# A change to a kernel

A Trainium2 kernel in raw Bass. Each change is traced through the code before it is run; then its result is given, and at the end why.

## The inputs

From the reference program:

~~~python
kernel_name = 'mk_macaron_d1_jaxref_r8_d8ef2b'
_drawn_inputs = setup_inputs
def setup_inputs(seed: int=0):
    np.random.seed(seed)
    _w = jnp.asarray
    def _L0_attn_setup():
        import jax, jax.numpy as jnp
        import numpy as np
        D_MODEL = 128
        N_HEADS = 16
        D_HEAD = D_MODEL // N_HEADS
        BATCH = 2
        SEQ = 256
        key = jax.random.key(seed)
        ks = jax.random.split(key, 5)
        s = 1.0 / np.sqrt(D_MODEL)
        return {'x': jax.random.normal(ks[0], (BATCH, SEQ, D_MODEL), dtype=jnp.float32), 'W_qkv': jax.random.normal(ks[1], (3 * D_MODEL, D_MODEL), dtype=jnp.float32) * s, 'b_qkv': jax.random.normal(ks[2], (3 * D_MODEL,), dtype=jnp.float32) * 0.01, 'W_out': jax.random.normal(ks[3], (D_MODEL, D_MODEL), dtype=jnp.float32) * s, 'b_out': jax.random.normal(ks[4], (D_MODEL,), dtype=jnp.float32) * 0.01}
    _L0_attn_in = _L0_attn_setup()
    def _L0_ffn_setup():
        import jax, jax.numpy as jnp
        import numpy as np
        B, S, D = (2, 256, 128)
        H, E, P, K = (8, 8, 128, 2)
        SCALE = 1.0 / np.sqrt(P)
        def _get_sel_gate(x, w, route_scale):
            logits = jnp.einsum('bsd,ed->bse', x, w).astype(jnp.float32)
            raw = logits.reshape(x.shape[0], x.shape[1], H, E)
            probs = jax.nn.sigmoid(raw)
            vals, idx = jax.lax.top_k(probs, K)
            vals = vals / jnp.clip(vals.sum(-1, keepdims=True), 1e-09)
            vals = vals * route_scale
            gate = (jax.nn.one_hot(idx, E, dtype=vals.dtype) * vals[..., None]).sum(-2)
            return gate
        key = jax.random.key(seed)
        ks = jax.random.split(key, 8)
        std = 1.0 / np.sqrt(D)
        return {'x': jax.random.normal(ks[0], (B, S, D), jnp.float32), 'q_w': jax.random.normal(ks[1], (H * P, D), jnp.float32) * std, 'k_w': jax.random.normal(ks[2], (H * P, D), jnp.float32) * std, 'v_w': jax.random.normal(ks[3], (H * E, D, P), jnp.float32) * std, 'o_w': jax.random.normal(ks[4], (H * E, P, D), jnp.float32) * (1.0 / np.sqrt(H * P)), 'sel_v_w': jax.random.normal(ks[5], (H * E, D), jnp.float32) * std, 'sel_o_w': jax.random.normal(ks[6], (H * E, D), jnp.float32) * std, 'route_scale': jnp.ones((1,), jnp.float32)}
    _L0_ffn_in = _L0_ffn_setup()
    _d = {'L0_attn_x': _L0_attn_in['x'], 'L0_attn_W_qkv': _L0_attn_in['W_qkv'], 'L0_attn_b_qkv': _L0_attn_in['b_qkv'], 'L0_attn_W_out': _L0_attn_in['W_out'], 'L0_attn_b_out': _L0_attn_in['b_out'], 'L0_ffn_q_w': _L0_ffn_in['q_w'], 'L0_ffn_k_w': _L0_ffn_in['k_w'], 'L0_ffn_v_w': _L0_ffn_in['v_w'], 'L0_ffn_o_w': _L0_ffn_in['o_w'], 'L0_ffn_sel_v_w': _L0_ffn_in['sel_v_w'], 'L0_ffn_sel_o_w': _L0_ffn_in['sel_o_w'], 'L0_ffn_route_scale': _L0_ffn_in['route_scale']}
    _x0 = _d['L0_attn_x']
    _d['L0_attn_x'] = jax.random.normal(jax.random.fold_in(jax.random.key(seed), 1), (4, 512, 128), dtype=_x0.dtype)
    del _x0
    return _d
def setup_inputs(seed=0):
    import zlib
    import numpy as np
    out = dict(_drawn_inputs(seed))
    spreads = {}
    factors = {'L0_attn_b_qkv': 5.929, 'L0_attn_b_out': 5.428}
    for name, (base, spread) in spreads.items():
        noise = np.random.default_rng([zlib.crc32(name.encode()), seed]).standard_normal(out[name].shape)
        drawn = base * np.exp(spread * noise) if base else spread * noise
        out[name] = jnp.asarray(drawn.astype(out[name].dtype))
    for name, factor in factors.items():
        out[name] = (out[name] * factor).astype(out[name].dtype)
    return out
~~~

## The kernel

This version passes the check below. Parts that the changes do not touch are left out, as marked.

~~~python
from contextlib import ExitStack
import numpy as np
import concourse.bass as bass
from concourse import mybir
F32 = mybir.dt.float32
F32R = mybir.dt.float32r
BF16 = mybir.dt.bfloat16
ALU = mybir.AluOpType
ACT = mybir.ActivationFunctionType
AX = mybir.AxisListType
B, S, D = 4, 512, 128
P = 128
QT = S // P
H, E = 8, 8
HE = H * E
G = 4
NH, DH = 16, 8
NG, GH = 4, 4
# ... lines 19 to 33 left out
class Chain:
    def __init__(self, eng, sem):
        self.eng, self.sem, self.done, self.base = eng, sem, 0, 0
# ... lines 37 to 42 left out
    def link(self, ins):
        self.then(ins)
        self.settle()
    def enter(self, i, per):
        self.before, self.per = self.done + 0, per
# ... lines 48 to 51 left out
def macaron_kernel(nc, x, W_qkv, b_qkv, W_out, b_out, q_w, k_w, v_w, o_w, sel_v_w, sel_o_w, route_scale, out):
    ctx = ExitStack()
    with ctx:
        def sb(name, shape, dt=F32, at=ctx):
            return at.enter_context(nc.sbuf_tensor(name, shape, dt))
        def sem(name):
            return ctx.enter_context(nc.semaphore(name))
        xs = sb("xs", [P, B * QT, D])
        wv = sb("wv", [P, 2, HE, P], F32R)
        wo = sb("wo", [P, 2, HE, D], F32R)
# ... lines 62 to 65 left out
        wks = sb("wks", [D, NG, P])
# ... lines 67 to 70 left out
        bst = sb("bst", [P, 2 * NG + 2])
# ... lines 72 to 86 left out
        xT = sb("xT", [D, S])
# ... lines 88 to 104 left out
        with base:
            qk = sb("qk", [P, NG, 2, S], F32R, base)
# ... lines 107 to 114 left out
        with base:
            raw = sb("raw", [P, 4, E, P], F32, base)
# ... lines 117 to 126 left out
        bank = [ctx.enter_context(nc.psum_tensor(f"bank{i}", [P, 512], F32)) for i in range(8)]
# ... lines 128 to 130 left out
        qc = bank[7]
        kc = bank[5]
# ... lines 133 to 139 stand in the diff
        dve_own = sem("dve_own")
        act_own = sem("act_own")
        tr_small = sem("tr_small")
        mh_mm = sem("mh_mm")
        mh_scaled = sem("mh_scaled")
# ... lines 145 to 151 stand in the diff
        xt_mm = sem("xt_mm")
        xt_ready = sem("xt_ready")
        lg_mm = sem("lg_mm")
        lg_exp = sem("lg_exp")
        prep_done = sem("prep_done")
        gates_in = sem("gates_in")
# ... lines 158 to 169 left out
        gn_ready = sem("gn_ready")
# ... lines 171 to 183 left out
        qk_mm = sem("qk_mm")
        qk_hi = sem("qk_hi")
        qk_masked = sem("qk_masked")
        qk_ready = sem("qk_ready")
# ... lines 188 to 204 left out
        experts_in = [sem(f"experts_in{i}") for i in range(4)]
# ... lines 206 to 212 left out
        def _(sp):
            sp.dma_start(xs[:, 0:QT, :], x_v[:, 0:QT, :]).then_inc(x_first, 16)
            sp.dma_start(selraw[0:HE, :], sel_v_w).then_inc(small_in, 16)
            sp.dma_start(selraw[HE:2 * HE, :], sel_o_w).then_inc(small_in, 16)
            sp.dma_start(qraw[:], q_w.rearrange("(h p) d -> p h d", p=P)).then_inc(small_in, 16)
            sp.dma_start(kraw[:], k_w.rearrange("(h p) d -> p h d", p=P)).then_inc(small_in, 16)
            sp.dma_start(wraw[:], W_qkv.rearrange("(t p) d -> p t d", p=P)).then_inc(small_in, 16)
            sp.dma_start(woraw[:], W_out).then_inc(small_in, 16)
            sp.dma_start(braw[:], b_qkv.rearrange("(a n) -> a n", a=1)).then_inc(small_in, 16)
            sp.dma_start(bout[:], b_out.rearrange("(a n) -> a n", a=1)).then_inc(small_in, 16)
# ... lines 223 to 229 stand in the diff
            with sp.Fori(0, B) as b:
                sp.wait_ge(x_ffn, b + (B + 2))
                sp.dma_start(out_v[:, bass.ts(b, QT), :], xs[:, bass.ts(b, QT), :]).then_inc(stored, 16)
            sp.wait_ge(stored, 16 * B)
        @block.tensor
        def _(pe):
            mm, tr = nc.tensor.matmul, nc.tensor.transpose
            def split3(o, hi, lo, rhi, rlo):
                mm(o, hi, rhi, start=True, stop=False)
                mm(o, hi, rlo, start=False, stop=False)
                return mm(o, lo, rhi, start=False, stop=True)
            def prep_transpose(n, at=qc):
# ... lines 242 to 245 left out
            def prep_logits(n, at=qc):
                pe.wait_ge(xt_ready, n + 1)
                for k in range(QT):
                    last = mm(at[:, k * P:(k + 1) * P], xT[:, k * P:(k + 1) * P], selT[:], start=True, stop=True)
                last.then_inc(lg_mm, 1)
# ... lines 251 to 257 left out
            for h in range(H):
                last = mm(bank[2 + h // 4][:, (h % 4) * P:(h % 4 + 1) * P], qraw[:, h, :], kraw[:, h, :],
# ... lines 260 to 263 left out
            for c in range(2 * NG + 2):
                mm(bank[4][:, c:c + 1], brow[0:1, c, :], ones[0:1, 0:1], start=True, stop=True)
            mm(bank[5][:, 0:NH * DH], ones[0:1, :], bvrow[0:1, :], start=True, stop=True)
            mm(bank[5][:, P:P + 1], ones[0:1, :], rsraw[0:1, :], start=True, stop=True).then_inc(rows_mm, 1)
# ... lines 268 to 284 stand in the diff
                    if k == 0:
                        pe.wait_ge(q_lo, q + h + 1)
# ... lines 287 to 290 left out
                def values(h, k, half):
# ... lines 292 to 296 left out
                    e = slice(h * E + half * G, h * E + (half + 1) * G)
                    split3(gb[half][:], xhl[:, 0, c], xhl[:, 1, c], wv[:, 0, e, :], wv[:, 1, e, :]).then_inc(done, 1)
# ... lines 299 to 306 left out
                def context(h, shared):
# ... lines 308 to 315 left out
                def outputs(h, k, half):
# ... lines 317 to 323 left out
                    e = slice(h * E + half * G, h * E + (half + 1) * G)
                    split3(gb[2 + half][:], chl[:, 0, c], chl[:, 1, c], wo[:, 0, e, :], wo[:, 1, e, :]).then_inc(done, 1)
                return query, score, values, transposes, context, outputs
            def ffn_begin(f):
                query, _, values, _, _, _ = ffn_steps(f, 0, True)
                if f == 1:
                    pe.wait_ge(x_mha, B + 1)
                query(0)
                for k in range(QT):
                    values(0, k, 0)
# ... lines 334 to 340 stand in the diff
                    more, past = h < H - 1, h >= 1
                    for k in range(QT):
                        if more:
                            values(h + 1, k, 0)
                        if past and k > 0:
                            outputs(h - 1, k, 0)
                        score(h, k)
                        if more and k == QT - 1:
                            query(h + 1)
                        if k >= 1:
                            transposes(h, k - 1)
                        if more:
                            values(h + 1, k, 1)
                        if past and k == 0:
                            outputs(h - 1, k, 0)
                        if k == QT - 1 and more:
# ... lines 357 to 366 stand in the diff
                if not last:
                    next_query(0)
# ... lines 369 to 372 left out
                context(H - 1, not last)
                for k in range(QT):
# ... lines 375 to 377 left out
                    outputs(H - 1, k, 0)
                    outputs(H - 1, k, 1)
            def mha_steps(b, first):
                t = B + b
                m = MU * b
                def free(what):
# ... lines 384 to 389 left out
                    if kind == "score":
                        pe.wait_ge(m_max, m + i + 1 - (MU if at < 0 else 0))
                    elif kind == "values":
# ... lines 393 to 399 stand in the diff
                        pe.wait_ge(qk_ready, 2 * NG * b + 2 * g)
                    if g == 0 and not first:
                        pe.wait_ge(m_added, NG * b - 1)
                        pe.wait_ge(on_ready, NG * b - 3)
                    if g == 1 and not first:
                        pe.wait_ge(m_added, NG * b)
                        pe.wait_ge(on_ready, NG * b - 2)
                    if g >= 2:
                        pe.wait_ge(m_added, NG * b + g - 1)
                    if g == 2 and not first:
                        pe.wait_ge(on_ready, NG * b - 1)
# ... lines 411 to 417 stand in the diff
                    for k in range(QT):
                        last = mm(o[:, k * P:(k + 1) * P], xT[:, k * P:(k + 1) * P], wvT[:], start=True, stop=True)
                    last.then_inc(mv_mm, 1)
                def score(i):
                    g, k, j = i // GU, i // GH % QT, i % GH
                    if i % GU == 0:
                        pe.wait_ge(qk_ready, 2 * NG * b + 2 * g + 2)
                    free(("score", i))
                    r = slice(R * j, R * j + R)
                    mm(bank[PLACE["score", i] % 3][:], qk[r, g, 0, k * P:(k + 1) * P], qk[r, g, 1, :],
                       start=True, stop=True).then_inc(ms_mm, 1)
                def maxima(g):
                    pe.wait_ge(m_split, NG * b + g + 1)
                    for k in range(QT):
                        last = tr(kc[:, k * P:(k + 1) * P],
# ... lines 433 to 443 left out
                def context(a):
# ... lines 445 to 476 left out
            def mha_finish(prev, s, alone, next_qk):
                b = prev[-1]
                _, _, _, _, maxima, score_t, context, out_transposes, output_transposes, output_product = prev[:-1]
# ... lines 480 to 484 left out
                if s == 3:
                    if not alone:
                        pe.wait_ge(qk_ready, next_qk + 2)
                    maxima(NG - 1)
                if s in (0, 16, 32):
                    if not alone:
                        pe.wait_ge(qk_ready, next_qk + 2 + s // 8)
# ... lines 492 to 494 left out
            def mha_stage(b, first, last):
                t, m = B + b, MU * b
                steps = mha_steps(b, first)
                free, stack, value_product, score, maxima, score_t, context, out_transposes, _, _ = steps
                if not last:
                    next_stack = mha_steps(b + 1, False)[1]
                if not first:
                    prev = mha_steps(b - 1, False) + (b - 1,)
                for s in range(MU):
# ... lines 504 to 509 left out
                    score(s)
                    if not first:
                        mha_finish(prev, s, False, 2 * NG * b)
                    if i >= 0:
# ... lines 514 to 521 stand in the diff
                    if s == 44:
# ... lines 523 to 543 stand in the diff
            mha_stage(B - 1, False, True)
            finish = mha_steps(B - 1, False) + (B - 1,)
# ... lines 546 to 555 left out
        def _(act):
            activation = nc.scalar.activation
            def prep(n, at=qc):
                act.wait_ge(xt_mm, n + 1)
                activation(xT[:], at[:], ACT.Copy).then_inc(xt_ready, 1)
# ... lines 561 to 578 stand in the diff
                q, u = 8 * n, UNITS * n
                def query(h):
                    act.wait_ge(q_mm, q + h + 1)
                    activation(qhl[:, 0, :], qc[:], ACT.Copy).then_inc(q_hi, 1)
                def context(h):
                    act.wait_ge(av_mm, q + h + 1)
                    activation(chl[:, 0, :], qc[:], ACT.Copy).then_inc(c_hi, 1)
                def values(h, k):
# ... lines 587 to 593 stand in the diff
                        last = activation(vt[:, i % 2, e * P:(e + 1) * P], gb[0][:, e * P:(e + 1) * P], ACT.Copy,
                                          scale=gate[:, k, h * E + e:h * E + e + 1])
                    last.then_inc(v_act, 1)
                def softmax(h, k):
# ... lines 598 to 601 left out
                    activation(pp[:, i % 2, :], sbk[i % 2][:], ACT.Exp, bias=nmin[:, h % 2, k:k + 1], scale=-1.0,
                               accum_out=den[:, h % 2, k:k + 1]).then_inc(s_exp, 1)
                def copy_pt(h, k):
# ... lines 605 to 608 left out
                    activation(pt[:, :, k * P:(k + 1) * P], tb[:].rearrange("p (c q) -> p c q", c=QT),
                               ACT.Copy).then_inc(pt_act, 1)
                def outputs(h, k):
                    i = QT * h + k
                    act.wait_ge(o0_mm, u + i + 1)
                    if k == 0:
                        act.wait_ge(gn_ready, q + h + 1)
# ... lines 616 to 620 left out
                    for e in range(G):
                        last = activation(o[:, e * D:(e + 1) * D], gb[2][:, e * D:(e + 1) * D], ACT.Copy,
                                          scale=gn[:, h % 2, k, e:e + 1])
                    last.then_inc(o_act, 1)
                return query, context, values, softmax, copy_pt, outputs
            def ffn_begin(f):
                query, _, values, _, _, _ = ffn_steps(f, 0, True)
                if f == 1:
                    act.wait_ge(x_mha, B + 1)
                query(0)
# ... lines 631 to 637 stand in the diff
                for h in range(H):
                    more, past = h < H - 1, h >= 1
                    for k in range(QT):
                        if more:
                            values(h + 1, k)
                        if past and k > 0:
                            outputs(h - 1, k)
                        softmax(h, k)
                        if more and k == QT - 1:
                            query(h + 1)
                        if past and k == 0:
# ... lines 649 to 658 stand in the diff
                if not last:
                    next_query(0)
# ... lines 661 to 663 left out
                context(H - 1)
                for k in range(QT):
                    if not last and k < QT - 1:
                        next_values(0, k + 1)
# ... lines 668 to 680 stand in the diff
                        act.wait_ge(mav_mm, QT * NG * b + i // GH - 1)
                    activation(pm[:, i % (2 * GH), :], bank[3 + i % 2][:], ACT.Exp).then_inc(m_exp, 1)
                def copy_out(g):
                    act.wait_ge(mav_mm, QT * NG * b + QT * (g + 1))
                    if g >= 1:
                        act.wait_ge(ott_mm, NG * b + g)
                    elif not first:
                        act.wait_ge(proj_mm, b)
                    activation(oT[:], tb[:], ACT.Copy).then_inc(ot_ready, 1)
                def copy_output():
                    act.wait_ge(ont_mm, b + 1)
                    activation(oT[:], qc[:], ACT.Copy).then_inc(ont_ready, 1)
                return stack, softmax, copy_out, copy_output
# ... lines 694 to 701 left out
            def mha_stage(b, first, last):
                t = B + b
                stack, softmax, copy_out, _ = mha_steps(b, first)
                for s in range(MU):
                    g, w = s // GU, s % GU
                    if not first:
# ... lines 708 to 730 stand in the diff
            mha_stage(B - 1, False, True)
            for s in range(TAIL):
                mha_finish(mha_steps(B - 1, False), s)
# ... lines 734 to 739 left out
        def _(dve):
            v = nc.vector
            own = Chain(dve, dve_own)
            PREP = 13 + 3 * (E - 1)
# ... lines 744 to 761 left out
            def denominators(n):
                dve.wait_ge(lg_exp, n + 1)
                own.link(v.memset(cnt[:], 0.0))
                own.link(v.tensor_scalar_add(pr, pr, 1.0))
            def sigmoids(half):
                o = xn[:, half * QT // 2:(half + 1) * QT // 2, :]
                own.link(v.reciprocal(o, o))
            def ranks(*distances):
                for k in distances:
                    own.link(v.tensor_tensor(cmp_[:, :, 0:E - k], pr[:, :, 0:E - k], pr[:, :, k:E], ALU.is_ge))
                    own.link(v.tensor_tensor(cnt[:, :, k:E], cnt[:, :, k:E], cmp_[:, :, 0:E - k], ALU.add))
                    own.link(v.tensor_tensor(cnt[:, :, 0:E - k], cnt[:, :, 0:E - k], cmp_[:, :, 0:E - k], ALU.subtract))
            def mask_best():
                return v.tensor_tensor(cmp_[:], cnt[:], thr[:].unsqueeze(1).to_broadcast([P, M, E]), ALU.is_lt)
            def choose():
                own.link(v.tensor_tensor(pr, pr, cmp_[:], ALU.mult))
                own.link(v.tensor_reduce(gsum[:], pr, AX.X, ALU.add))
            def over_sum():
                own.link(v.tensor_scalar_max(gsum[:], gsum[:], 1e-9))
                own.link(v.reciprocal(gsum[:], gsum[:]))
                own.link(v.tensor_tensor(gsum[:].rearrange("p (t g) -> p t g", t=QT),
                                         gsum[:].rearrange("p (t g) -> p t g", t=QT),
                                         rsb[:].unsqueeze(1).to_broadcast([P, QT, 2 * H]), ALU.mult))
            def weights():
                own.link(v.tensor_tensor(pr, pr, gsum[:].unsqueeze(2).to_broadcast([P, M, E]), ALU.mult))
            def gates(n):
                denominators(n)
                sigmoids(0)
                sigmoids(1)
                ranks(*range(1, E))
                own.link(mask_best())
                choose()
                over_sum()
                weights()
            def commit_x():
                own.link(v.tensor_copy(xhl[:, 0, :], xT[:]))
                v.tensor_tensor(xhl[:, 1, :], xT[:], xhl[:, 0, :].bitcast(F32), ALU.subtract).then_inc(prep_done, 1)
            def commit_gates():
                v.tensor_copy(gate[:].rearrange("p t d -> p (t d)"), xn[:].rearrange("p t d -> p (t d)"))\
                    .then_inc(gates_in, 1)
# ... lines 802 to 815 left out
            heads = braw[:].rearrange("p (h c) -> p h c", h=NH)
# ... lines 817 to 825 left out
            v.tensor_copy(bvrow[:].rearrange("p (h c) -> p h c", h=NH), heads[:, :, 2 * DH:3 * DH]).then_inc(setup_rows, 1)
# ... lines 827 to 830 left out
            for r in range(3):
                c = slice(DH * r, DH * r + DH)
                v.tensor_scalar_mul(wqs[:].rearrange("p g (j r) -> p (g j) r", j=GH)[:, :, c], wh[:, :, 0:DH], MHA_SCALE)
                v.tensor_copy(wks[:].rearrange("p g (j r) -> p (g j) r", j=GH)[:, :, c], wh[:, :, DH:2 * DH])
            v.tensor_copy(wvT[:].rearrange("p (h c) -> p h c", h=NH), wh[:, :, 2 * DH:3 * DH])
            dve.wait_ge(rows_mm, 1)
            v.tensor_copy(bst[:], bank[4][:, 0:2 * NG + 2])
            v.tensor_copy(bvb[:], bank[5][:, 0:NH * DH])
            v.tensor_copy(rsb[:, 0:H], bank[5][:, P:P + 1].to_broadcast([P, H]))
            own.link(v.tensor_scalar_mul(rsb[:, H:2 * H], bank[5][:, P:P + 1].to_broadcast([P, H]), 0.5))
# ... lines 841 to 853 stand in the diff
            def ffn_steps(f, b, first):
# ... lines 855 to 858 left out
                def query(h):
                    dve.wait_ge(q_hi, q + h + 1)
                    v.tensor_tensor(qhl[:, 1, :], qc[:], qhl[:, 0, :].bitcast(F32), ALU.subtract).then_inc(q_lo, 1)
                def context(h):
                    dve.wait_ge(c_hi, q + h + 1)
                    v.tensor_tensor(chl[:, 1, :], qc[:], chl[:, 0, :].bitcast(F32), ALU.subtract).then_inc(c_lo, 1)
# ... lines 865 to 868 left out
                def values(h, k):
# ... lines 870 to 877 left out
                def outputs(h, k):
# ... lines 879 to 881 left out
                    if k == 0:
                        dve.wait_ge(gn_ready, q + h + 1)
# ... lines 884 to 896 left out
                def output_gates(h):
                    dve.wait_ge(s_exp, u + QT * (h + 1))
                    own.link(v.reciprocal(rden[:, h % 2, :], den[:, h % 2, :]))
                    v.tensor_tensor(gn[:, h % 2, :, :], gate[:, :, HE + h * E:HE + (h + 1) * E],
                                             rden[:, h % 2, :].unsqueeze(2).to_broadcast([P, QT, E]), ALU.mult)\
                        .then_inc(gn_ready, 1)
                return query, context, row_max, values, outputs, copy_pt, output_gates
            def ffn_begin(f):
                query, _, _, values, _, _, _ = ffn_steps(f, 0, True)
                query(0)
                for k in range(QT):
                    values(0, k)
            def ffn_stage(f, b, first, last):
                n, t = 4 * f + b, 8 * f + b
                q, nb = 8 * n, (b + 1) % B
                query, context, row_max, values, outputs, copy_pt, output_gates = ffn_steps(f, b, first)
                if not last:
                    next_query, _, _, next_values, _, _, _ = ffn_steps(f, b + 1, False)
                for h in range(H):
# ... lines 916 to 922 stand in the diff
                        if more and k == QT - 1:
                            query(h + 1)
                        if more:
# ... lines 926 to 957 stand in the diff
                for k in range(QT):
                    if not last and k < QT - 1:
                        next_values(0, k + 1)
# ... lines 961 to 972 stand in the diff
                        dve.wait_ge(mav_mm, QT * NG * b)
                    o = bank[PLACE["values", 0] % 3][:].rearrange("p (k h c) -> p k h c", k=QT, h=NH)
                    v.tensor_tensor(vext[:, :, :, 0:DH], o,
                                    bvb[:].rearrange("p (h c) -> p h c", h=NH).unsqueeze(1).to_broadcast([P, QT, NH, DH]),
                                    ALU.add).then_inc(vext_ready, 1)
                def row_max(i):
                    dve.wait_ge(ms_mm, m + i + 1)
                    if i % GU == 0 and (i >= 2 * GU or not first):
                        dve.wait_ge(m_split, NG * b + i // GU - 1)
                    v.tensor_reduce(mmax[:, i // GU % 2, i // GH % QT, i % GH:i % GH + 1],
                                    bank[PLACE["score", i] % 3][:], AX.X, ALU.max).then_inc(m_max, 1)
                def split_maxima(g):
                    dve.wait_ge(m_max, m + GU * (g + 1))
                    own.link(v.tensor_copy(mrow[:, :, :, 3 * DH], mmax[:, g % 2, :, :]))
                    v.tensor_tensor(mrow[:, :, :, 3 * DH + 1], mmax[:, g % 2, :, :],
                                    mrow[:, :, :, 3 * DH].bitcast(F32), ALU.subtract).then_inc(m_split, 1)
                def add_maxima(g):
                    dve.wait_ge(m_tr, NG * b + g + 1)
                    o = qk[:, g, 0, :]
                    v.tensor_tensor(o, o.bitcast(F32), kc[:], ALU.add).then_inc(m_added, 1)
                def over_sums(g):
                    dve.wait_ge(ott_mm, NG * b + g + 1)
                    if g == 0 and not first:
                        dve.wait_ge(ont_mm, b)
                    o = qc[:].rearrange("p (k j r) -> p k j r", k=QT, j=GH)
                    own.link(v.reciprocal(mrd[:], o[:, :, :, DH]))
                    v.tensor_tensor(oN[:, :, GH * g:GH * g + GH, :], o[:, :, :, 0:DH],
                                    mrd[:].unsqueeze(3).to_broadcast([P, QT, GH, DH]), ALU.mult).then_inc(on_ready, 1)
                def residual():
                    dve.wait_ge(proj_mm, b + 1)
                    xb = xs[:, bass.ts(b, QT), :]
                    o = bank[PLACE["output", 0] % 3][:].rearrange("p (k d) -> p k d", k=QT)
                    v.tensor_tensor(xb, xb, o, ALU.add).then_inc(x_mha, 1)
                return stack, values, row_max, split_maxima, add_maxima, over_sums, residual
# ... lines 1007 to 1014 left out
            def mha_stage(b, first, last):
                t, nb = B + b, (b + 1) % B
                stack, values, row_max, split_maxima, add_maxima, over_sums, _ = mha_steps(b, first)
                for s in range(MU):
                    g, w = s // GU, s % GU
                    if not first:
                        mha_finish(mha_steps(b - 1, False), s)
# ... lines 1022 to 1029 stand in the diff
                        split_maxima(g)
                    if g >= 1 and w == 4:
# ... lines 1032 to 1034 left out
                    if s == 12:
                        if last:
# ... lines 1037 to 1046 stand in the diff
                own.enter(b - 1, FFN_OWN)
                ffn_stage(0, b, False, False)
            own.leave(B - 2)
            ffn_stage(0, B - 1, False, True)
# ... lines 1051 to 1057 stand in the diff
                mha_stage(b, False, False)
            own.leave(B - 2)
            mha_stage(B - 1, False, True)
# ... lines 1061 to 1067 stand in the diff
            ffn_stage(1, 0, True, False)
            with dve.Fori(1, B - 1) as b:
# ... lines 1070 to 1074 left out
        def _(pool):
            g_ = nc.gpsimd
            own = Chain(pool, pool_own)
            PREP = 1
            def rstd_(n):
                pool.wait_ge(mv_ready, n + 1)
                own.link(g_.tensor_tensor(ve[:], mv[:, :, 1], eps[:], ALU.add))
                g_.tensor_tensor(rstd[:], ve[:], ph[:], ALU.pow).then_inc(rstd_ready, 1)
            own.link(g_.memset(ident[:], 0.0))
            g_.affine_select(out=ident[:], in_=ident[:], compare_op=ALU.not_equal, fill=1.0, base=0,
                             pattern=[[-1, P]], channel_multiplier=1).then_inc(ident_set, 1)
# ... lines 1086 to 1091 stand in the diff
                def fold_values(h, k):
                    i = QT * h + k
                    pool.wait_ge(v_dve, u + i + 1)
                    a = vt[:, i % 2, :]
                    own.link(g_.tensor_tensor(a[:, 0:2 * P], a[:, 0:2 * P], a[:, 2 * P:4 * P], ALU.add))
                    if k == 0 and (h >= 2 or not first):
                        pool.wait_ge(av_mm, 8 * n + h - 1)
                    g_.tensor_tensor(vv[:, h % 2, k, :], a[:, 0:P], a[:, P:2 * P], ALU.add).then_inc(v_fold, 1)
                def add_outputs(h, k):
                    i = QT * h + k
                    pool.wait_ge(o_dve, u + i + 1)
                    g_.tensor_tensor(acc[:, k, :], acc[:, k, :], ot[:, i % 2, :], ALU.add).then_inc(o_acc, 1)
                return fold_values, add_outputs
# ... lines 1105 to 1108 left out
            def fold_outputs(f, b):
                pool.wait_ge(o_acc, (UNITS - QT) * (4 * f + b + 1))
                own.link(g_.tensor_tensor(acc[:, :, 0:2 * D], acc[:, :, 0:2 * D], acc[:, :, 2 * D:4 * D], ALU.add))
                own.link(g_.tensor_tensor(acc[:, :, 0:D], acc[:, :, 0:D], acc[:, :, D:2 * D], ALU.add))
                xb = xs[:, bass.ts(b, QT), :]
                g_.tensor_tensor(xb, xb, acc[:, :, 0:D], ALU.add).then_inc(x_ffn, 1)
            def ffn_stage(f, b, first, last):
                t = 8 * f + b
                fold_values, add_outputs = ffn_steps(f, b, first)
                if not last:
                    next_fold, _ = ffn_steps(f, b + 1, False)
                for h in range(H):
                    for k in range(QT):
                        if h < H - 1:
                            fold_values(h + 1, k)
                        if h >= 2:
# ... lines 1125 to 1131 stand in the diff
                for k in range(QT):
                    if not last and k < QT - 1:
# ... lines 1134 to 1146 left out
            g_.memset(mrow[:].bitcast(F32), 0.0).then_inc(mrow_set, 1)
            def mask(b, g):
                for c in range(2):
                    pool.wait_ge(qk_hi, 2 * NG * b + 2 * g + c + 1)
                    o = qk[:, g, c, :]
                    g_.tensor_tensor(o, o.bitcast(F32), bst[:, 2 * NG + c:2 * NG + c + 1].to_broadcast([P, S]),
                                     ALU.mult).then_inc(qk_masked, 1)
# ... lines 1154 to 1189 left out
~~~

## The check

Each version is built for the chip and then run in the instruction-level simulator with its race detector on. The run must end, and the outputs must be finite and agree with the reference within bounds. A version can fail by a data race, a semaphore race, a deadlock, NaN or inf, wrong values, a read of memory that it has not written, or a refusal by the build. The simulator fills memory that was never written with NaN and refuses most reads of bytes that still belong to an earlier tile.

## Change 1, to the kernel above

~~~diff
--- before.py
+++ after.py
@@ -133,7 +133,7 @@
         x_first = sem("x_first")
         x_rest = sem("x_rest")
         small_in = sem("small_in")
-        raw_free = sem("raw_free")
+        raw_free = [sem(f"raw_free{i}") for i in range(4)]
         ones_set = sem("ones_set")
         ident_set = sem("ident_set")
         pool_own = sem("pool_own")
@@ -145,7 +145,7 @@
         setup_rows = sem("setup_rows")
         rows_mm = sem("rows_mm")
         sel_ready = sem("sel_ready")
-        act_setup = sem("act_setup")
+        experts_hi = sem("experts_hi")
         mv_ready = sem("mv_ready")
         rstd_ready = sem("rstd_ready")
         xn_ready = sem("xn_ready")
@@ -223,7 +223,7 @@
             sp.dma_start(rsraw[:], route_scale.rearrange("(a n) -> a n", a=1)).then_inc(small_in, 16)
             for n in range(2 * H):
                 if n >= 4:
-                    sp.wait_ge(raw_free, n - 3)
+                    sp.wait_ge(raw_free[n % 4], n // 4)
                 src = (wv_v, wo_v)[n % 2][:, (n // 2) * E:(n // 2 + 1) * E, :]
                 sp.dma_start(raw[:, n % 4], src).then_inc(experts_in[n % 4], 16)
             sp.dma_start(xs[:, QT:, :], x_v[:, QT:, :]).then_inc(x_rest, 16)
@@ -268,17 +268,19 @@
             prep_transpose(0)
             pe.wait_ge(sel_ready, 1)
             prep_logits(0)
-            def ffn_steps(f, b, first):
+            def ffn_steps(f, b, first, last=False):
                 n = 4 * f + b
                 t = 8 * f + b
                 q, s_, u = 8 * n, UNITS * n, UNITS * n
                 def query(h):
                     if h == 0:
-                        pe.wait_ge(prep_done, n + 1 + f)
+                        pe.wait_ge(prep_done, n + 1)
                     if h >= 2 or not first:
                         pe.wait_ge(c_lo, q + h - 1)
-                    if h == 3:
-                        pe.wait_ge(lg_exp, t + 2)
+                    if h == 3 and not last:
+                        pe.wait_ge(lg_exp, n + 2)
+                    elif h == 3 and f == 0:
+                        pe.wait_ge(xt_ready, t + 2)
                     split3(qc[:], mh[:, 0, h, :], mh[:, 1, h, :], xhl[:, 0, :], xhl[:, 1, :]).then_inc(q_mm, 1)
                 def score(h, k):
                     i = QT * h + k
@@ -334,7 +336,7 @@
                     values(0, k, 1)
             def ffn_stage(f, b, first, last):
                 t, q = 8 * f + b, 8 * (4 * f + b)
-                query, score, values, transposes, context, outputs = ffn_steps(f, b, first)
+                query, score, values, transposes, context, outputs = ffn_steps(f, b, first, last)
                 if not last:
                     next_query, _, next_values, _, _, _ = ffn_steps(f, b + 1, False)
                 for h in range(H):
@@ -357,10 +359,10 @@
                             transposes(h, k)
                         if past:
                             outputs(h - 1, k, 1)
-                        if (h, k) == (2, 0):
+                        if (h, k) == (2, 0) and not (f and last):
                             pe.wait_ge(c_lo, q + 2)
                             prep_transpose(t + 1)
-                        if (h, k) == (2, 1):
+                        if (h, k) == (2, 1) and not last:
                             prep_logits(t + 1)
                     if more:
                         context(h, True)
@@ -393,7 +395,10 @@
                         pe.wait_ge(vext_ready, b + 1)
                     else:
                         pe.wait_ge(x_mha, b + 1)
-                def stack(g):
+                def stack(g, part):
+                    if part == 1:
+                        mm(kc[:], wks[:, g, :], xT[:], start=True, stop=True).then_inc(qk_mm, 1)
+                        return
                     if g == 0:
                         pe.wait_ge(xt_ready, t + 1)
                     if g >= 1:
@@ -411,7 +416,6 @@
                     if g == 3 and not first:
                         pe.wait_ge(ont_ready, b)
                     mm(qc[:], wqs[:, g, :], xT[:], start=True, stop=True).then_inc(qk_mm, 1)
-                    mm(kc[:], wks[:, g, :], xT[:], start=True, stop=True).then_inc(qk_mm, 1)
                 def value_product():
                     free(("values", 0))
                     o = bank[PLACE["values", 0] % 3]
@@ -514,8 +518,8 @@
                         score_t(i)
                     if i >= GH and i % GH == 2:
                         context(i // GH - 1)
-                    if g < NG - 1 and w == 8:
-                        stack(g + 1)
+                    if g < NG - 1 and w in (8, 10):
+                        stack(g + 1, w // 2 - 4)
                     if g in (1, 2) and w == 3:
                         pe.wait_ge(qk_ready, 2 * NG * b + 2 * g + 2)
                         maxima(g - 1)
@@ -523,21 +527,26 @@
                         pe.wait_ge(qk_ready, 2 * NG * (b + 1))
                         prep_transpose(t + 1, kc)
                     if s == 48:
-                        prep_logits(t + 1, kc)
+                        if last:
+                            prep_logits(t + 1, kc)
                         pe.wait_ge(qk_ready, 2 * NG * (b + 1))
                         out_transposes(0)
                     if s == 51:
-                        pe.wait_ge(lg_exp, t + 2)
+                        if last:
+                            pe.wait_ge(lg_exp, B + 1)
+                        else:
+                            pe.wait_ge(xt_ready, t + 2)
                         maxima(2)
-                    if s == 56 and not last:
-                        next_stack(0)
+                    if s in (56, 58) and not last:
+                        next_stack(0, s // 2 - 28)
             ffn_begin(0)
             ffn_stage(0, 0, True, False)
             with pe.Fori(1, B - 1) as b:
                 ffn_stage(0, b, False, False)
             ffn_stage(0, B - 1, False, True)
             pe.wait_ge(x_ffn, B + 1)
-            mha_steps(0, True)[1](0)
+            for part in range(2):
+                mha_steps(0, True)[1](0, part)
             mha_stage(0, True, False)
             with pe.Fori(1, B - 1) as b:
                 mha_stage(b, False, False)
@@ -561,18 +570,22 @@
             def prep_exp(n, at=qc):
                 act.wait_ge(lg_mm, n + 1)
                 activation(xn[:].rearrange("p t d -> p (t d)"), at[:], ACT.Exp, scale=-1.0).then_inc(lg_exp, 1)
+            def experts(*heads):
+                for n in heads:
+                    act.wait_ge(experts_in[n % 4], 16 * (n // 4 + 1))
+                    w = (wv, wo)[n % 2]
+                    h = n // 2
+                    activation(w[:, 0, h * E:(h + 1) * E, :], raw[:, n % 4], ACT.Copy).then_inc(experts_hi, 1)
             act.wait_ge(mh_mm, 1)
             for h in range(2):
                 last = activation(mf[:, 4 * h:4 * h + 4, :].rearrange("p h d -> p (h d)"), bank[2 + h][:], ACT.Copy,
                                   scale=-FFN_SCALE)
             last.then_inc(mh_scaled, 1)
+            experts(0, 1, 2)
             prep(0)
+            experts(3)
             prep_exp(0)
-            for n in range(2 * H):
-                act.wait_ge(experts_in[n % 4], 16 * (n // 4 + 1))
-                w = (wv, wo)[n % 2]
-                h = n // 2
-                activation(w[:, 0, h * E:(h + 1) * E, :], raw[:, n % 4], ACT.Copy).then_inc(act_setup, 1)
+            experts(*range(4, 2 * H))
             def ffn_steps(f, b, first):
                 n = 4 * f + b
                 t = 8 * f + b
@@ -587,7 +600,7 @@
                     i = QT * h + k
                     act.wait_ge(v0_mm, u + i + 1)
                     if i == 0:
-                        act.wait_ge(gates_in, n + 1 + f)
+                        act.wait_ge(gates_in, n + 1)
                     if i >= 2 or not first:
                         act.wait_ge(v_fold, u + i - 1)
                     for e in range(G):
@@ -631,7 +644,7 @@
                 for k in range(QT):
                     values(0, k)
             def ffn_stage(f, b, first, last):
-                t = 8 * f + b
+                n, t = 4 * f + b, 8 * f + b
                 query, context, values, softmax, copy_pt, outputs = ffn_steps(f, b, first)
                 if not last:
                     next_query, _, next_values, _, _, _ = ffn_steps(f, b + 1, False)
@@ -649,10 +662,10 @@
                             outputs(h - 1, k)
                         if k == 2:
                             copy_pt(h, 1)
-                        if (h, k) == (2, 0):
+                        if (h, k) == (2, 0) and not (f and last):
                             prep(t + 1)
-                        if (h, k) == (2, 2):
-                            prep_exp(t + 1)
+                        if (h, k) == (2, 2) and not last:
+                            prep_exp(n + 1)
                     if more:
                         copy_pt(h, QT - 1)
                         context(h)
@@ -668,13 +681,12 @@
                     outputs(H - 1, k)
             def mha_steps(b, first):
                 m = MU * b
-                def stack(g):
+                def stack(g, c):
                     if not first:
                         act.wait_ge(mb_mm, m - MU + GU * (g + 1))
-                    for c in range(2):
-                        act.wait_ge(qk_mm, 2 * NG * b + 2 * g + c + 1)
-                        activation(qk[:, g, c, :], (qc, kc)[c][:], ACT.Identity,
-                                   bias=bst[:, c * NG + g:c * NG + g + 1]).then_inc(qk_hi, 1)
+                    act.wait_ge(qk_mm, 2 * NG * b + 2 * g + c + 1)
+                    activation(qk[:, g, c, :], (qc, kc)[c][:], ACT.Identity,
+                               bias=bst[:, c * NG + g:c * NG + g + 1]).then_inc(qk_hi, 1)
                 def softmax(i):
                     act.wait_ge(mb_mm, m + i + 1)
                     if i >= 2 * GH or not first:
@@ -708,23 +720,24 @@
                         mha_finish(mha_steps(b - 1, False), s)
                     if s >= LAG:
                         softmax(s - LAG)
-                    if g < NG - 1 and w == 9:
-                        stack(g + 1)
+                    if g < NG - 1 and w in (9, 11):
+                        stack(g + 1, w // 2 - 4)
                     if s in (46, 62):
                         copy_out(s // 16 - 2)
                     if s == 45:
                         prep(t + 1, kc)
-                    if s == 49:
-                        prep_exp(t + 1, kc)
-                    if s == 57 and not last:
-                        mha_steps(b + 1, False)[0](0)
+                    if s == 49 and last:
+                        prep_exp(B, kc)
+                    if s in (57, 59) and not last:
+                        mha_steps(b + 1, False)[0](0, s // 2 - 28)
             ffn_begin(0)
             ffn_stage(0, 0, True, False)
             with act.Fori(1, B - 1) as b:
                 ffn_stage(0, b, False, False)
             ffn_stage(0, B - 1, False, True)
             act.wait_ge(x_ffn, B + 1)
-            mha_steps(0, True)[0](0)
+            for c in range(2):
+                mha_steps(0, True)[0](0, c)
             mha_stage(0, True, False)
             with act.Fori(1, B - 1) as b:
                 mha_stage(b, False, False)
@@ -841,13 +854,29 @@
             dve.wait_ge(mh_scaled, 1)
             own.link(v.tensor_copy(mh[:, 0, :, :], mf[:]))
             v.tensor_tensor(mh[:, 1, :, :], mf[:], mh[:, 0, :, :].bitcast(F32), ALU.subtract)
-            gates(0)
-            for n in range(2 * H):
-                w = (wv, wo)[n % 2]
-                h = n // 2
-                dve.wait_ge(act_setup, n + 1)
-                v.tensor_tensor(w[:, 1, h * E:(h + 1) * E, :], raw[:, n % 4],
-                                w[:, 0, h * E:(h + 1) * E, :].bitcast(F32), ALU.subtract).then_inc(raw_free, 1)
+            def experts(*heads):
+                for h in heads:
+                    dve.wait_ge(experts_hi, 2 * h + 1)
+                    v.tensor_tensor(wv[:, 1, h * E:(h + 1) * E, :], raw[:, 2 * h % 4],
+                                    wv[:, 0, h * E:(h + 1) * E, :].bitcast(F32), ALU.subtract)\
+                        .then_inc(raw_free[2 * h % 4], 1)
+            experts(0, 1)
+            denominators(0)
+            sigmoids(0)
+            experts(2)
+            sigmoids(1)
+            experts(3)
+            ranks(1, 2)
+            experts(4)
+            ranks(3, 4)
+            experts(5)
+            ranks(5, 6, 7)
+            experts(6)
+            own.link(mask_best())
+            choose()
+            over_sum()
+            weights()
+            experts(7)
             commit_x()
             commit_gates()
             dve.wait_ge(x_rest, 16)
@@ -916,7 +945,7 @@
                     more, past = h < H - 1, h >= 1
                     for k in range(QT):
                         row_max(h, k)
-                        if h == H - 1 and k == QT - 1:
+                        if h == H - 1 and k == QT - 1 and not last:
                             commit_x()
                         if k % 2 == 1:
                             copy_pt(h, k - 1)
@@ -926,32 +955,33 @@
                             values(h + 1, k)
                         if past:
                             outputs(h - 1, k)
-                        if (h, k) == (1, 2):
+                        if (h, k) == (1, 2) and not (f and last):
                             dve.wait_ge(x_ffn, n + 1)
                             statistics(nb)
-                        if (h, k) == (H - 1, 0):
+                        if (h, k) == (H - 1, 0) and not last:
                             choose()
-                        if (h, k) == (H - 1, 1):
+                        if (h, k) == (H - 1, 1) and not last:
                             over_sum()
-                        if (h, k) == (H - 1, 2):
+                        if (h, k) == (H - 1, 2) and not last:
                             weights()
-                    if h == 1:
+                    if h == 1 and not (f and last):
                         normalise(t + 1, nb)
                     if h == H - 1 and not last:
                         next_query(0)
                     output_gates(h)
-                    if h == 2:
-                        denominators(t + 1)
-                    if h in (2, 3):
+                    if h == 2 and not last:
+                        denominators(n + 1)
+                    if h in (2, 3) and not last:
                         sigmoids(h - 2)
-                    if h in (3, 4, 5, 6):
+                    if h in (3, 4, 5, 6) and not last:
                         ranks(*((7,), (1, 2), (3, 4), (5, 6))[h - 3])
-                    if h == H - 2:
+                    if h == H - 2 and not last:
                         own.link(mask_best())
                     if more:
                         context(h)
-                dve.wait_ge(gn_ready, q + H)
-                commit_gates()
+                if not last:
+                    dve.wait_ge(gn_ready, q + H)
+                    commit_gates()
                 if not last:
                     next_values(0, 0)
                 context(H - 1)
@@ -961,12 +991,11 @@
                     outputs(H - 1, k)
             def mha_steps(b, first):
                 m = MU * b
-                def stack(g):
-                    for c in range(2):
-                        dve.wait_ge(qk_masked, 2 * NG * b + 2 * g + c + 1)
-                        o = qk[:, g, c, :]
-                        v.scalar_tensor_tensor(o, (qc, kc)[c][:], bst[:, c * NG + g:c * NG + g + 1], o.bitcast(F32),
-                                               ALU.add, ALU.add).then_inc(qk_ready, 1)
+                def stack(g, c):
+                    dve.wait_ge(qk_masked, 2 * NG * b + 2 * g + c + 1)
+                    o = qk[:, g, c, :]
+                    v.scalar_tensor_tensor(o, (qc, kc)[c][:], bst[:, c * NG + g:c * NG + g + 1], o.bitcast(F32),
+                                           ALU.add, ALU.add).then_inc(qk_ready, 1)
                 def values():
                     dve.wait_ge(mv_mm, b + 1)
                     if not first:
@@ -1022,8 +1051,8 @@
                     if s == V_STEP:
                         values()
                     row_max(s)
-                    if g < NG - 1 and w == 11:
-                        stack(g + 1)
+                    if g < NG - 1 and w in (11, 13):
+                        stack(g + 1, w // 2 - 5)
                     if w == GU - 1:
                         if first and g == 0:
                             dve.wait_ge(mrow_set, 1)
@@ -1037,10 +1066,12 @@
                             dve.wait_ge(x_mha, 2)
                         statistics(nb)
                     if s == 28:
-                        dve.wait_ge(lg_exp, t + 1)
+                        if first:
+                            dve.wait_ge(gates_in, B)
+                        dve.wait_ge(xt_ready, t + 1)
                         normalise(t + 1, nb)
-                    if s == 59 and not last:
-                        mha_steps(b + 1, False)[0](0)
+                    if s in (59, 61) and not last:
+                        mha_steps(b + 1, False)[0](0, s // 2 - 29)
             ffn_begin(0)
             ffn_stage(0, 0, True, False)
             with dve.Fori(1, B - 1) as b:
@@ -1051,7 +1082,8 @@
             dve.wait_ge(x_ffn, B + 1)
             own.link(v.memset(vext[:, :, :, DH:DH + 1], 1.0))
             own.link(v.memset(vext[:, :, :, DH + 1:], 0.0))
-            mha_steps(0, True)[0](0)
+            for c in range(2):
+                mha_steps(0, True)[0](0, c)
             mha_stage(0, True, False)
             with dve.Fori(1, B - 1) as b:
                 own.enter(b - 1, MHA_OWN)
@@ -1061,7 +1093,7 @@
             for s in range(TAIL):
                 mha_finish(mha_steps(B - 1, False), s)
                 if s == 5:
-                    gates(2 * B)
+                    gates(B)
             commit_x()
             commit_gates()
             ffn_begin(1)
@@ -1086,6 +1118,11 @@
             g_.memset(ptick[:], 0.0).then_inc(x_ffn, 1)
             pool.wait_ge(ones_set, 1)
             rstd_(0)
+            for h in range(H):
+                pool.wait_ge(experts_hi, 2 * h + 2)
+                g_.tensor_tensor(wo[:, 1, h * E:(h + 1) * E, :], raw[:, (2 * h + 1) % 4],
+                                 wo[:, 0, h * E:(h + 1) * E, :].bitcast(F32), ALU.subtract)\
+                    .then_inc(raw_free[(2 * h + 1) % 4], 1)
             def ffn_steps(f, b, first):
                 n = 4 * f + b
                 u = UNITS * n
@@ -1125,7 +1162,7 @@
                             add_outputs(h - 1, k)
                     if h == 0 and not first:
                         fold_outputs(f, b - 1)
-                    if h == 1:
+                    if h == 1 and not (f and last):
                         rstd_(t + 1)
                 if not last:
                     next_fold(0, 0)
~~~

### Trace

1. Hunks in order.
 - `raw_free` becomes four semaphores. `act_setup` becomes `experts_hi`.
 - SP's wait for slot `n % 4` becomes `raw_free[n % 4] >= n // 4`.
 - PE `ffn_steps` gains `last`. The counts on `prep_done` and `lg_exp` change, and some stages skip `prep_transpose` or `prep_logits`.
 - PE `stack(g)` becomes `stack(g, part)`: qc at w=8, kc at w=10. The next stage's parts come at s=56 and 58.
 - PE s=48 and s=51: logits run only in the last MHA stage, and otherwise the wait is on `xt_ready`.
 - ACT: `experts` is interleaved with `prep(0)`, counts change, and `stack(g, c)` moves to w=9 and 11, with s=57 and 59 for the next stage.
 - DVE: `experts` handles wv only, between pieces of the gates. Skips are added for `last`, and `stack(g, c)` goes to w=11 and 13, with s=59 and 61 for the next stage. s=28 waits on `gates_in` and `xt_ready`.
 - Pool: computes the low part of wo from raw slots 1 and 3, and skips one `rstd_`.

2. Do the raw slots recycle correctly? DVE `experts(h)` reads slot `2 * h % 4` (0, 2, 0, ...), and Pool reads `(2 * h + 1) % 4` (1, 3, 1, ...). For n=4, SP waits `raw_free[0] >= 1`, which DVE h=0 gives. For n=7 it waits `raw_free[3] >= 1`, which Pool h=1 gives. For n=15 it waits `raw_free[3] >= 3`, from Pool h=1, 3, 5. ACT's read of a slot is covered by `experts_hi` at 2h+1 or 2h+2, which both readers wait for. Each of the four semaphores has one incrementing engine. The recycling holds.

3. Can setup lock up? ACT runs experts 0, 1, 2, then `prep(0)`, then 3, then `prep_exp(0)`. DVE `experts(0, 1)` needs `experts_hi >= 3`, met before `prep(0)`. `denominators(0)` needs `lg_exp >= 1`, which needs expert 3 only; slot 3 is loaded without a `raw_free` wait. ACT's n=4 needs DVE h=0 only. No cycle shows here.

4. Does Pool's late read of raw meet an FFN write? PE starts on `prep_done`, which now orders DVE's reads but not Pool's h=6 and h=7 reads of slots 1 and 3. If `qhl` or `vt` share bytes with those slots through `base`, ACT could overwrite them. The allocations are in left-out lines, so this stays a possibility only. The first ACT `values` with i >= 2 waits `v_fold`, which comes after Pool's loop, so the exposure is limited to the first tiles.

5. Are the gate counts consistent? `prep_done` and `gates_in` are 1 at setup, +3 in f=0 (b=0..2), and +1 after MHA, so 5; f=1 b=0 has n=4 and waits for 5. `lg_exp` is 1, then 4, then 5 from `prep_exp(B)`; f=1 adds three to make 8. `lg_mm` follows the same sequence. The last f=0 stage (t=3) waits `xt_ready >= 5`, given by `prep(4)`. In MHA b=0 (t=4), s=51 waits `xt_ready >= 6`, given by `prep(5)` at s=45. DVE's `gates_in >= 4` is its own earlier work, already issued. All of these can be met.

6. Does splitting `stack` endanger kc? For g=1, part 0 at w=8 carries the `m_added` waits and part 1 follows in PE order at w=10. `maxima` uses kc at w=3, outside that window. For the next stage, part 0 waits for `m_added` of maxima 0 to 2 before part 1 writes kc. The last one before the preparation transpose is part 1 of stack 3, at s=42. The transpose into kc at s=44 must come after DVE has read that product, so its wait matters.

7. Where is that product consumed? Each stage has 64 steps: `g, k, j = i // GU, i // GH % QT, i % GH` with QT=4 and GH=4 gives GU=16, and `copy_out(s // 16 - 2)` agrees. Each `qk_ready` increment in the printed code comes from DVE `stack(g, c)`. In stage b=0, the two calls before it give 2. Stack 1 gives 3 and 4 at s=11 and 13, stack 2 gives 5 and 6 at s=27 and 29, and stack 3 gives 7 at s=43 and 8 at s=45.

8. Does PE's wait at s=44 allow for the eighth increment at DVE s=45? PE step 44 issues `score(44)`, then under `if s == 44:` meets `pe.wait_ge(qk_ready, 2 * NG * (b + 1))`, which is 8. Until it is met PE issues nothing more, so `score(45)` has not run and `ms_mm` stands at 45. DVE step 45 first runs `row_max(s)`, whose line is `dve.wait_ge(ms_mm, m + i + 1)`, that is 46. Only after it comes `if g < NG - 1 and w in (11, 13): stack(g + 1, w // 2 - 5)`, where w=13 gives part 1. So DVE waits for the 46th score, PE waits for the eighth `qk_ready`, and each is behind the other in its in-order stream.

9. Could another increment break the cycle? PE's queue can pull weight loads ahead, but the Trainium skill states that matmuls start and complete in program order, so `score(45)` cannot pass the blocked transpose. The eighth increment belongs to the kc half of stack 3. ACT's half at w=11 (s=43) and Pool's mask can both finish, so `qk_masked` reaches 8; DVE is simply not at that instruction yet. In the old code both halves followed `row_max(43)`, which needed only 44 scores, so PE's wait at s=44 could be met. The move to w=13 crosses that point. The cycle does not depend on timing.

10. Do the other moved halves meet the same trap? PE's `maxima(g-1)` at s=19 needs 4, given at DVE s=13. At s=35 it needs 6, given at s=29. The next stage's pair arrives at DVE s=59 and 61, with scores 59 and 61 issued by PE before it leaves the stage. `mha_finish` at s=0 needs `next_qk + 2`, given by s=61. At s=16 and 32 it needs 4 and 6, given at s=13 and 29. Only s=44 fails.

11. Ranking: the raw overlap of step 4 is possible but rests on unseen allocations. The cycle of steps 8 and 9 is certain in the first MHA stage on every schedule, with PE held at s=44 and DVE at s=45. The forecast is a deadlock.

Verdict before the run: it deadlocks (chance of passing: 3 in 100).

### Result

The version deadlocked.

~~~text
DeadlockException: Deadlock detected!
simulate(): machine quiescent with 13 timeline(s) still parked — deadlock:
  Core 0: PE waits for DVE, DVE waits for PE.
  The program has branches, so an instruction said to be still to come may never run.
  Core 0: PE is stuck at I-3340 (EventSemaphore, just before kernel.py:244): qk_ready (Sem157) is 7 and must be >= 8. DVE I-14746 (TensorScalarPtr, kernel.py:997) would add 1, but comes 1 instruction after I-14744, where DVE is stuck; 16 more instructions would add to it.
  Core 0: DVE is stuck at I-14744 (TensorReduce, kernel.py:1011): ms_mm (Sem158) is 45 and must be >= 46. PE I-3346 (Matmult, kernel.py:431) would add 1, but comes 5 instructions after I-3340, where PE is stuck;
~~~

## Trying a fix

Steps 8 and 9 found this cycle. The message's PE wait has `qk_ready` at 7, needing 8; its DVE wait has `ms_mm` at 45, needing 46. The preparation transpose must follow `score(45)`. No other printed place repeats the slip.

~~~diff
--- before.py
+++ after.py
@@ -524,5 +524,5 @@
                         pe.wait_ge(qk_ready, 2 * NG * b + 2 * g + 2)
                         maxima(g - 1)
-                    if s == 44:
+                    if s == 45:
                         pe.wait_ge(qk_ready, 2 * NG * (b + 1))
                         prep_transpose(t + 1, kc)
~~~

PE now issues `score(45)` before it waits, so `row_max(45)` can finish and DVE can give the eighth `qk_ready`. The wait still protects `kc`. ACT runs `softmax(45 - LAG)` before `prep(t + 1, kc)`, so its wait at step 45 should close no new cycle, although the score-transposition lines are left out. The main risk is a later fault in stages that the deadlock kept from running, or one in left-out lines. Chance of passing: 82 in 100.

The patched version passed the check.

The run confirms that PE's wait at `if s == 45:` can be met and shows no second fault; it was not run on a chip. The patch cures the fault and keeps both split halves. It gives up the one-step lead of the transpose over ACT's `prep(t + 1, kc)`, which stays at s=45. Another place to mend is DVE's step 45, with the kc half before `row_max(45)`; the transpose would then not have to follow `score(45)`. That was not run.

## Why change 1 failed

The deciding rule comes from the code and the message: each engine runs its stream in order, and each awaited increment lies beyond the other engine's blocked wait. A chip would hang as well, since the wait can never be met on any timing.

The trace in hindsight. The forecast was right, and step 8 decided it. Step 5's "All of these can be met" holds only as a count: `xt_ready >= 6` needs the transpose behind the stuck wait, as step 8 shows. Step 4 rests on left-out allocations, and its limit to the first tiles is shown for ACT's `values` alone. Step 9's `qk_masked` reaching 8 rests on Pool calls left out. The patched version keeps Pool's loop unchanged and passes the race detector, so step 4's doubt brought no reported race in the simulator; that settles nothing about the chip.

To carry over. When some or all of a producer's work moves to a later step of an interleaved schedule, compare the step of each consumer's wait with the new step, including what that producer itself must wait for first from the consumer's stream, directly or through another engine.
